# A change to a kernel

A Trainium2 kernel in Tile for eight cores. Each change is traced through the code before it is run; then its result is given, and at the end why.

## The inputs

From the reference program:

~~~python
kernel_name = 'mk_decoder_postln_d1_seqx_r8_ae8476'
~~~

The reference program's inputs, by name, type and shape, before any split over the cores:

~~~text
x: bfloat16 [16, 56, 128]
ctx_1024: bfloat16 [16, 1500, 128]
mask_1x1xSxS2_ff0: bfloat16 [1, 1, 56, 1500]
L0_attn_Wq: bfloat16 [128, 128]
L0_attn_bq: bfloat16 [128]
L0_attn_Wk: bfloat16 [128, 128]
L0_attn_bk: bfloat16 [128]
L0_attn_Wv: bfloat16 [128, 128]
L0_attn_bv: bfloat16 [128]
L0_attn_Wo: bfloat16 [128, 128]
L0_attn_bo: bfloat16 [128]
L0_attn_slopes: bfloat16 [16]
L0_xattn_Wq: bfloat16 [128, 128]
L0_xattn_bq: bfloat16 [128]
L0_xattn_Wk: bfloat16 [128, 128]
L0_xattn_bk: bfloat16 [128]
L0_xattn_Wv: bfloat16 [128, 128]
L0_xattn_bv: bfloat16 [128]
L0_xattn_Wo: bfloat16 [128, 128]
L0_xattn_bo: bfloat16 [128]
L0_ffn_shared_w1: bfloat16 [512, 128]
L0_ffn_shared_b1: bfloat16 [512]
L0_ffn_shared_w2: bfloat16 [128, 512]
L0_ffn_shared_b2: bfloat16 [128]
L0_ffn_router_w: bfloat16 [8, 128]
L0_ffn_router_b: bfloat16 [8]
L0_ffn_spec_w1: bfloat16 [8, 512, 128]
L0_ffn_spec_b1: bfloat16 [8, 512]
L0_ffn_spec_w2: bfloat16 [8, 128, 512]
L0_ffn_spec_b2: bfloat16 [8, 128]
~~~

## The kernel

This version passes the check below. Parts that the changes do not touch are left out, as marked.

~~~python
import math
import ml_dtypes
import numpy as np
import concourse.bass as bass
import concourse.tile as tile
from concourse import mybir
BF = mybir.dt.bfloat16
F32 = mybir.dt.float32
AF = mybir.ActivationFunctionType
ALU = mybir.AluOpType
AX = mybir.AxisListType
NB = 2
Q = 56
TOK = NB * Q
D = 128
KT = 12
KP = 125
SK = 1500
NE = 8
FF = 512
# ... lines 21 to 24 left out
def input_shard_spec():
    return {
        "x": (CORES, None, None),
        "ctx_1024": (CORES, None, None),
        "L0_ffn_spec_w1": (CORES, None, None),
        "L0_ffn_spec_w2": (CORES, None, None),
    }
def _tables():
    p = np.arange(128)
    own = ((p[:, None] % 64) // 8 == np.arange(8)[None, :]).astype(np.float32)
    kpos = np.zeros((128, 64), np.float32)
    lim = np.zeros((128, 2), np.float32)
    for base in (0, 64):
        kpos[base, :Q] = np.arange(Q) - (Q - 1)
        kpos[base + 1, :Q] = np.arange(Q)
        lim[base, 1] = 3e38
        lim[base + 1, 0] = -3e38
    m4 = ((p[:, None] % 32) // 8 == np.arange(4)[None, :]).astype(np.float32)
# ... lines 43 to 48 stand in the diff
    ins = {k: v[tuple(slice(None) for _ in v.shape)] for k, v in ins.items()}
    out = outs[0][:, :, :]
    bt_np = _tables()
    bt_d = nc.inline_tensor(bt_np, name="bt_tab")
    NBT = bt_np.shape[1]
    with (
        tc.sbuf_pool(name="cst", bufs=1) as cst,
        tc.sbuf_pool(name="wrk", bufs=1) as wrk,
        tc.sbuf_pool(name="prob", bufs=3) as prob,
        tc.manual_schedule(),
    ):
        psA_cm = tc.psum_pool(name="psA", bufs=1)
        psA = psA_cm.__enter__()
        def bank(slot, name, dtype=F32):
            return psA.tile([128, 512] if dtype == F32 else [128, 1024], dtype, name=name, tag=f"a{slot}", bufs=1)
        bt = cst.tile([128, NBT], BF, name="bt")
        x_sb = cst.tile([TOK, D], BF, name="x_sb")
        w1 = [cst.tile([128, D], BF, name=f"w1_{i}") for i in range(4)]
        w2 = [cst.tile([128, D], BF, name=f"w2_{i}") for i in range(4)]
        ctxT = [cst.tile([128, SK], BF, name=f"ctxT{b}") for b in range(NB)]
        ctxr = cst.tile([NB * REM, D], BF, name="ctxr")
        bcol = [cst.tile([128, 1], BF, name=f"bcol{i}") for i in range(6)]
        sl = cst.tile([128, 8], BF, name="sl")
        msk = cst.tile([2 * Q, SK // 2], BF, name="msk")
        mskt = cst.tile([128, 2 * KP], BF, name="mskt")
        rtw = cst.tile([NE, D], BF, name="rtw")
        shw1 = cst.tile([128, 4, D], BF, name="shw1")
        shw2 = cst.tile([128, FF], BF, name="shw2")
        spw1 = cst.tile([128, 4, D], BF, name="spw1")
        spw2 = cst.tile([128, FF], BF, name="spw2")
        zrow = cst.tile([128, 3, D], BF, name="zrow")
        b2m = cst.tile([128, D], BF, name="b2m")
        b1r = cst.tile([128, D], BF, name="b1r")
        ones = cst.tile([128, 32], BF, name="ones")
        one0 = cst.tile([128, TOK], BF, name="one0")
        epsc = cst.tile([128, 1], F32, name="epsc")
        mhalf = cst.tile([128, 1], F32, name="mhalf")
        xT = wrk.tile([128, NB, 64], BF, name="xT")
        v1 = wrk.tile([128, 16, NB, 9], BF, name="v1")
        combp = wrk.tile([128, 128], BF, name="combp")
        warmer = cst.tile([128, 512], BF, name="warmer")
        SP.dma_start(out=x_sb[:], in_=ins["x"].rearrange("b q d -> (b q) d"))
        ACT.dma_start(out=bt[:], in_=bt_d[:, :])
        SP.dma_start(out=w1[0][:], in_=ins["L0_attn_Wq"])
        ACT.dma_start(out=w1[1][:], in_=ins["L0_attn_Wk"])
        ACT.preload_act_table_set("natural_log_exp_and_others")
        SP.dma_start(out=w1[2][:], in_=ins["L0_attn_Wv"])
        SP.dma_start(out=w2[1][:], in_=ins["L0_xattn_Wk"])
        SP.dma_start_transpose(out=ctxT[0][:, :SK - REM], in_=ins["ctx_1024"][0, :SK - REM])
        ACT.dma_start(out=w1[3][:], in_=ins["L0_attn_Wo"])
        ACT.dma_start(out=w2[2][:], in_=ins["L0_xattn_Wv"])
        SP.dma_start(out=ctxr[:], in_=ins["ctx_1024"][:, SK - REM:])
        SP.dma_start(out=w2[0][:], in_=ins["L0_xattn_Wq"])
        for h in range(2):
            SP.dma_start(out=msk[Q * h:Q * h + Q], in_=ins["mask_1x1xSxS2_ff0"][0, 0, :, SK // 2 * h:SK // 2 * (h + 1)])
        SP.dma_start(out=spw1[:], in_=ins["L0_ffn_spec_w1"][0].rearrange("(c p) d -> p c d", c=4))
        SP.dma_start(out=spw2[:], in_=ins["L0_ffn_spec_w2"][0])
        SP.dma_start_transpose(out=ctxT[1][:, :SK - REM], in_=ins["ctx_1024"][1, :SK - REM])
        SP.dma_start(out=shw1[:], in_=ins["L0_ffn_shared_w1"].rearrange("(c p) d -> p c d", c=4))
        SP.dma_start(out=shw2[:], in_=ins["L0_ffn_shared_w2"])
        SP.dma_start(out=w2[3][:], in_=ins["L0_xattn_Wo"])
        for r in range(2):
            SP.dma_start(out=mskt[64 * r:64 * r + Q], in_=ins["mask_1x1xSxS2_ff0"][0, 0, :, SK - 2 * KP:])
        def bias_col(i, n):
            POOL.dma_start(out=bcol[i][:], in_=ins[n].unsqueeze(1))
        for r in range(2):
            POOL.dma_start(out=sl[64 * r:64 * r + 64, :],
                           in_=ins["L0_attn_slopes"][8 * r:8 * r + 8].unsqueeze(0).to_broadcast([64, 8]))
# ... lines 117 to 120 left out
        DVE.memset(zrow[:], 0.0)
        POOL.dma_start(out=zrow[0:1, 0], in_=ins["L0_attn_bo"].unsqueeze(0))
        slr = cst.tile([128, 8, Q], BF, name="slr")
        lim = bt[:, 200:202]
        POOL.tensor_scalar(out=slr[:], in0=sl[:].unsqueeze(2).to_broadcast([128, 8, Q]), scalar1=lim[:, 0:1],
# ... lines 126 to 129 left out
        DVE.memset(v1[:], 0.0)
        for b in range(NB):
            DVE.memset(v1[64 * b:64 * b + Q, :, b, 8:9], 1.0)
        DVE.memset(epsc[:], EPS)
        DVE.memset(one0[:], 0.0)
        DVE.memset(one0[0:1, :], 1.0)
        DVE.memset(b1r[:], 0.0)
        DVE.memset(b2m[:], 0.0)
        DVE.memset(combp[:], 0.0)
        DVE.memset(combp[:, 8:9], 1.0)
        DVE.memset(ones[:], 1.0)
        DVE.memset(mhalf[:], -0.5)
        DVE.memset(warmer[:], 0.0)
        POOL.dma_start(out=zrow[0:1, 1], in_=ins["L0_xattn_bo"].unsqueeze(0))
        POOL.dma_start(out=b2m[0:8], in_=ins["L0_ffn_spec_b2"])
        POOL.dma_start(out=b2m[8:9], in_=ins["L0_ffn_shared_b2"].unsqueeze(0))
        POOL.dma_start(out=zrow[0:1, 2, :NE], in_=ins["L0_ffn_router_b"].unsqueeze(0))
        POOL.dma_start(out=rtw[:], in_=ins["L0_ffn_router_w"])
        POOL.dma_start(out=b1r[0:4], in_=ins["L0_ffn_shared_b1"].rearrange("(c p) -> c p", c=4))
        POOL.dma_start(out=b1r[4:36], in_=ins["L0_ffn_spec_b1"].rearrange("e (c p) -> (e c) p", c=4))
        o = 0
        ident = bt[:, o:o + 128]; o += 128
        own8 = bt[:, o:o + 8]; o += 8
        kpos = bt[:, o:o + 64]; o += 64
        lim = bt[:, o:o + 2]; o += 2
        m4 = bt[:, o:o + 4]; o += 4
        eq = bt[:, o:o + Q]; o += Q
        def ln_stats(r, name):
            st = wrk.tile([TOK, 6], F32, name=name + "_st")
            mv = wrk.tile([TOK, 2], F32, name=name + "_mv")
            DVE.bn_stats(out=st[:], in_=r)
            DVE.bn_aggr(out=mv[:], in_=st[:])
            return mv
        def rstd_act(mv, name):
            rs = wrk.tile([TOK, 1], F32, name=name + "_rs")
            lv = wrk.tile([TOK, 1], F32, name=name + "_lv")
            ACT.activation(out=lv[:], in_=mv[:, 1:2], func=AF.Ln, bias=epsc[:TOK, 0:1])
            ACT.activation(out=rs[:], in_=lv[:], func=AF.Exp, scale=-0.5)
            return rs
        def rstd_pool(mv, name):
            rs = wrk.tile([TOK, 1], F32, name=name + "_rs")
            ve = wrk.tile([TOK, 1], F32, name=name + "_ve")
            DVE.tensor_scalar(out=ve[:], in0=mv[:, 1:2], scalar1=EPS, scalar2=None, op0=ALU.add)
            POOL.tensor_tensor(out=rs[:], in0=ve[:], in1=mhalf[:TOK], op=ALU.pow)
            return rs
        def normalise(mv, rs, r, o):
            DVE.tensor_scalar(out=o, in0=r, scalar1=mv[:, 0:1], scalar2=rs[:, 0:1], op0=ALU.subtract, op1=ALU.mult)
        def w_T(slot, w, name, evict):
            pt = bank(slot, name + "_p", BF)
# ... lines 179 to 186 left out
        def q_scale(qps, bias, name):
            qs = wrk.tile([128, TOK], BF, name=name + "_s")
            DVE.tensor_scalar(out=qs[:], in0=qps, scalar1=bias, scalar2=1.0 / math.sqrt(8.0), op0=ALU.add, op1=ALU.mult)
            return qs
        def q_block(qs, b, name):
            t = wrk.tile([128, 8, Q], BF, name=f"{name}_{b}")
            DVE.tensor_tensor(out=t[:], in0=qs[:, Q * b:Q * b + Q].unsqueeze(1).to_broadcast([128, 8, Q]),
                              in1=own[:], op=ALU.mult)
            return t
        def warm(slot, n, w=128):
            scratch = bank(slot, "scratch")
            for _ in range(n):
                PE.matmul(scratch[:, :w], ident, warmer[:, :w], start=True, stop=True)
        own = cst.tile([128, 8, Q], BF, name="own")
        k2 = [cst.tile([128, SK], BF, name=f"k2_{b}") for b in range(NB)]
        v2 = [cst.tile([KP, KT, D], BF, name=f"v2_{b}") for b in range(NB)]
        def keys(slot, b, h, evict):
            t = bank(slot, f"pk2_{b}{h}")
            PE.matmul(t[:, :500], wk2T, ctxT[b][:, 500 * h:500 * h + 500], start=True, stop=True)
            if evict == "act":
                ACT.activation(out=k2[b][:, 500 * h:500 * h + 500], in_=t[:, :500], func=AF.Identity, bias=bcol[3][:, 0:1])
            else:
                DVE.tensor_scalar(out=k2[b][:, 500 * h:500 * h + 500], in0=t[:, :500], scalar1=bcol[3][:, 0:1],
                                  scalar2=None, op0=ALU.add)
        def values_mm(b, h, t):
            for i in range(4):
                k = 4 * h + i
                PE.matmul(t[:KP, 128 * i:128 * i + 128], ctxT[b][:, KP * k:KP * k + KP], wv2T, start=True, stop=True)
        def values_out(b, h, t):
            DVE.tensor_copy(out=v2[b][:, 4 * h:4 * h + 4].rearrange("p t d -> p (t d)"), in_=t[:KP, :])
        px = bank(0, "px", BF)
        PE.transpose(px[:, :TOK], x_sb[:], ident[:TOK, :TOK])
        DVE.tensor_copy(out=xT[:, :, :Q], in_=px[:, :TOK].rearrange("p (b q) -> p b q", b=NB))
        wqT = w_T(1, w1[0], "wqT", by_dve)
        DVE.tensor_copy(out=own[:], in_=own8.unsqueeze(2).to_broadcast([128, 8, Q]))
        wkT = w_T(2, w1[1], "wkT", by_act)
        xTf = xT[:].rearrange("p b q -> p (b q)")
        pq = bank(4, "pq")
        PE.matmul(pq[:, :128], wqT, xTf, start=True, stop=True)
        pk = bank(5, "pk")
        PE.matmul(pk[:, :128], wkT, xTf, start=True, stop=True)
        kT = wrk.tile([128, NB, 64], BF, name="kT")
        qs1 = wrk.tile([128, NB, Q], BF, name="qs1")
        DVE.tensor_scalar(out=qs1[:], in0=pq[:, :128].rearrange("p (b q) -> p b q", b=NB)[:, :, :Q], scalar1=bcol[0][:, 0:1],
                          scalar2=1.0 / math.sqrt(8.0), op0=ALU.add, op1=ALU.mult)
        ACT.activation(out=kT[:].rearrange("p b q -> p (b q)"), in_=pk[:, :128], func=AF.Identity, bias=bcol[1][:, 0:1])
        qs1f = qs1[:].rearrange("p b q -> p (b q)")
        qb1 = [q_block(qs1f, b, "qb1") for b in range(NB)]
        wvT = w_T(3, w1[2], "wvT", by_act)
        s1 = [bank(6 + r, f"s1_{r}") for r in range(2)]
        def self_scores(b):
            for r in range(2):
                PE.matmul(s1[r][64 * b:64 * b + 64, :448], kT[64 * r:64 * r + 64, b],
                          qb1[b][64 * r:64 * r + 64].rearrange("p h q -> p (h q)"), start=True, stop=False)
        self_scores(0)
        pv = bank(0, "pv")
        PE.matmul(pv[:, :D], xTf, wvT, start=True, stop=True)
        self_scores(1)
        for r in range(2):
            for b in range(NB):
                PE.matmul(s1[r][64 * b:64 * b + 64, :448], kpos[64 * r:64 * r + 64, :],
                          slr[64 * r:64 * r + 64].rearrange("p h q -> p (h q)"), start=False, stop=True)
        for b in range(NB):
            DVE.tensor_copy(out=v1[64 * b:64 * b + Q, :, b, 0:8], in_=pv[64 * b:64 * b + Q, :D].rearrange("p (h d) -> p h d", d=8))
        p1 = wrk.tile([128, 2, 8, Q], BF, name="p1")
        for r in range(2):
            ACT.activation(out=p1[:, r].rearrange("p h q -> p (h q)"), in_=s1[r][:, :448], func=AF.Exp)
        wk2T = w_T(1, w2[1], "wk2T", by_dve)
        woT = w_T(2, w1[3], "woT", by_dve)
        prx = bank(3, "prx", BF)
        PE.transpose(prx[:, :NB * REM], ctxr[:], ident[:NB * REM, :NB * REM])
        for b in range(NB):
            DVE.tensor_copy(out=ctxT[b][:, SK - REM:], in_=prx[:, REM * b:REM * b + REM])
        wv2T = w_T(4, w2[2], "wv2T", by_dve)
        wq2T = w_T(0, w2[0], "wq2T", by_dve)
        pn = bank(5, "pn")
        for r in range(2):
            for h in range(8):
                e = 8 * r + h
                PE.matmul(pn[:Q, 18 * e:18 * e + 18], p1[:, r, h], v1[:, e].rearrange("p b n -> p (b n)"), start=True, stop=True)
        pn4 = pn[:Q, :288].rearrange("p (h b n) -> p h b n", h=16, b=NB)
        rd1 = wrk.tile([Q, 16, NB], F32, name="rd1")
        DVE.reciprocal(out=rd1[:], in_=pn4[:, :, :, 8])
        on1 = wrk.tile([Q, NB, 16, 8], BF, name="on1")
        DVE.tensor_tensor(out=on1[:].rearrange("p b h d -> p h b d"), in0=pn4[:, :, :, 0:8],
                          in1=rd1[:].unsqueeze(3).to_broadcast([Q, 16, NB, 8]), op=ALU.mult)
        keys(6, 0, 0, "act")
        keys(7, 0, 1, "act")
        pot = bank(2, "pot", BF)
        for b in range(NB):
            PE.transpose(pot[:, Q * b:Q * b + Q], on1[:, b].rearrange("p h d -> p (h d)"), ident[:Q, :Q])
        oT = wrk.tile([128, TOK], BF, name="oT")
        DVE.tensor_scalar(out=oT[:], in0=pot[:, :TOK], scalar1=bcol[2][:, 0:1], scalar2=None, op0=ALU.add)
        po1 = bank(3, "po1")
        PE.matmul(po1[:TOK, :D], ident[:TOK, :TOK], x_sb[:], start=True, stop=False)
        PE.matmul(po1[:TOK, :D], one0[:], zrow[:, 0], start=False, stop=False)
        keys(1, 0, 2, "act")
        PE.matmul(po1[:TOK, :D], oT[:], woT, start=False, stop=True)
        r1 = po1[:TOK, :D]
        mv1 = ln_stats(r1, "ln1")
        rs1 = rstd_act(mv1, "ln1")
        pm = bank(4, "pm", BF)
        for t in range(KT // 2):
            PE.transpose(pm[:KP, 128 * t:128 * t + 2 * Q], msk[:, KP * t:KP * t + KP], ident[:2 * Q, :2 * Q])
        em = cst.tile([KP, 2, KT // 2, Q], BF, name="em")
        ACT.activation(out=em[:].rearrange("p a t q -> p t a q"),
                       in_=pm[:KP, :768].rearrange("p (t c) -> p t c", t=KT // 2)[:, :, :2 * Q].rearrange("p t (a q) -> p t a q", a=2),
                       func=AF.Exp)
# ... lines 295 to 298 left out
        x1b = wrk.tile([TOK, D], BF, name="x1b")
        normalise(mv1, rs1, r1, x1b[:])
        px1 = bank(0, "px1", BF)
        PE.transpose(px1[:, :TOK], x1b[:], ident[:TOK, :TOK])
        x1T = wrk.tile([128, TOK], BF, name="x1T")
        DVE.tensor_copy(out=x1T[:], in_=px1[:, :TOK])
        keys(5, 1, 0, "act")
        pq2 = bank(1, "pq2")
        PE.matmul(pq2[:, :TOK], wq2T, x1T[:], start=True, stop=True)
        qs2 = q_scale(pq2[:, :TOK], bcol[4][:, 0:1], "qb2")
        qb2 = [q_block(qs2, 0, "qb2")]
        keys(0, 1, 1, "act")
        tv.append(bank(4, "pv2_2"))
        values_mm(0, 2, tv[2])
        warm(2, 3)
        values_out(0, 2, tv[2])
        x1 = wrk.tile([TOK, D], F32, name="x1")
        normalise(mv1, rs1, r1, x1[:])
# ... lines 317 to 322 stand in the diff
        NG = NB * 8
        probs, accs = {}, {}
        def scores(g):
            s2 = psX.tile([128, 3, 512], F32, name=f"s2_{g}", tag="sc", bufs=2)
            folded = g == NG - 1
            for k in range(3):
                u = 3 * g + k
                b, t, r = u // 24, (u % 24) // 2, u % 2
                if k == 0:
                    PE.matmul(s2[:, k, :256], ident, warmer[:, :256], start=True, stop=True)
                if folded:
                    PE.matmul(s2[:KP, k, :448], mskc[64 * r:64 * r + Q, KP * (t - KT + 2):KP * (t - KT + 2) + KP],
                              eqr[64 * r:64 * r + Q].rearrange("p h q -> p (h q)"), start=True, stop=False)
                PE.matmul(s2[:KP, k, :448], k2[b][64 * r:64 * r + 64, KP * t:KP * t + KP],
                          qb2[b][64 * r:64 * r + 64].rearrange("p h q -> p (h q)"), start=not folded, stop=True)
            p2 = prob.tile([KP, 3, 448], BF, name="p2", bufs=6)
            ACT.activation(out=p2[:], in_=s2[:KP, :, :448], func=AF.Exp)
            probs[g] = p2
        def masked(g):
# ... lines 342 to 344 left out
            p3 = prob.tile([KP, 3, 448], BF, name="p3", bufs=7)
            k = 0
            while k < 3:
# ... lines 348 to 350 left out
                DVE.tensor_tensor(out=p3[:, k:k + n].rearrange("p r (h q) -> p (r h) q", q=Q),
                                  in0=p2[:, k:k + n].rearrange("p r (h q) -> p (r h) q", q=Q),
                                  in1=em[:, t].unsqueeze(1).to_broadcast([KP, 8 * n, Q]), op=ALU.mult)
                k += n
            probs[g] = p3
        def pv_tile(b, t):
            if t == 0:
                accs[b] = psX.tile([128, 512], F32, name=f"a2_{b}", tag="sm", bufs=2)
            acc = accs[b]
            us = [24 * b + 2 * t + r for r in range(2)]
            ps = [probs[u // 3][:, u % 3] for u in us]
            for i in range(2):
                for g in range(4):
                    cs = slice((g % 2) * 224, (g % 2) * 224 + 224)
                    lhs = v2[b][:, t, 32 * g:32 * g + 32] if i == 0 else ones[:KP, :32]
                    PE.matmul(acc[32 * g:32 * g + 32, 224 * i:224 * i + 224], lhs, ps[g // 2][:, cs],
                              start=(t == 0 and i == 0), stop=(t == KT - 1), skip_group_check=True)
        own_w = cst.tile([128, 2 * FF], BF, name="own_w")
# ... lines 369 to 374 stand in the diff
        cc = cc_cm.__enter__()
        recv_w, recv_y = cc.sems
        late = {}
        def spare(name, dtype=F32):
            return psX.tile([128, 512] if dtype == F32 else [128, 1024], dtype, name=name, tag="sm", bufs=2)
        def expert_T(a, c2, dst, nm):
            pt = spare("pt_" + nm, BF)
            for c in range(4):
                PE.transpose(pt[:, 128 * c:128 * c + 128], a[:, c], ident)
                PE.transpose(pt[:, FF + 128 * c:FF + 128 * c + 128], c2[:, 128 * c:128 * c + 128], ident)
            DVE.tensor_copy(out=dst[:], in_=pt[:])
        def late_values(b, h):
            t = spare(f"pvl_{b}{h}")
            values_mm(b, h, t)
            values_out(b, h, t)
        def late_keys(b, h):
            t = spare(f"pkl_{b}{h}")
            PE.matmul(t[:, :500], wk2T, ctxT[b][:, 500 * h:500 * h + 500], start=True, stop=True)
            DVE.tensor_scalar(out=k2[b][:, 500 * h:500 * h + 500], in0=t[:, :500], scalar1=bcol[3][:, 0:1],
                              scalar2=None, op0=ALU.add)
        def small_weights():
            pt = spare("pt_w", BF)
            PE.transpose(pt[:, :NE], rtw[:], ident[:NE, :NE])
            PE.transpose(pt[:, 128:256], w2[3][:], ident)
            late["w"] = t = cst.tile([128, 256], BF, name="rt_wo2")
            DVE.tensor_copy(out=t[:, :NE], in_=pt[:, :NE])
            DVE.tensor_copy(out=t[:, 128:], in_=pt[:, 128:256])
            m4f = cst.tile([128, 4], F32, name="m4f")
            DVE.tensor_copy(out=m4f[:], in_=m4)
            late["wm"] = w2m = cst.tile([128, 4, D], BF, name="w2m")
            for j in range(4):
                POOL.tensor_scalar(out=w2m[:, j], in0=t[:, 128:], scalar1=m4f[:, j:j + 1], scalar2=1.0,
                                   op0=ALU.mult, op1=ALU.mult)
        bv2 = cst.tile([128, TOK], BF, name="bv2")
        POOL.tensor_copy(out=bv2[:], in_=bcol[5][:].to_broadcast([128, TOK]))
        eqr = cst.tile([128, 8, Q], BF, name="eqr")
# ... lines 411 to 416 stand in the diff
            elif g == 1:
                expert_T(spw1, spw2, own_w, "sp")
                late["inc_w"] = cc.remote_dma_broadcast_einops(all_w[:], own_w[:], remote_sem=recv_w,
                                                               repeat="R p f -> S p R f")
                for e in range(9):
                    POOL.tensor_copy(out=band[:, 4 * e:4 * e + 4],
                                     in_=ident[:, 4 * e:4 * e + 4].unsqueeze(2).to_broadcast([128, 4, TOK]))
            elif g == 2:
                qb2.append(q_block(qs2, 1, "qb2"))
            elif g in (3, 4, 5):
# ... lines 427 to 432 stand in the diff
                for r in range(2):
                    DVE.tensor_scalar(out=mskc[64 * r:64 * r + Q], in0=mskt[64 * r:64 * r + Q], scalar1=-3e38,
                                      scalar2=None, op0=ALU.max)
        rd2 = [wrk.tile([128, 224], F32, name=f"rd2_{b}") for b in range(NB)]
        def scale_rows(b):
            DVE.tensor_tensor(out=un2[:, :, b], in0=accs[b][:, 0:224].rearrange("p (j q) -> p j q", j=4),
                              in1=rd2[b][:].rearrange("p (j q) -> p j q", j=4), op=ALU.mult)
        scores(0)
        scores(1)
        for g in range(NG):
            if g + 2 < NG:
                scores(g + 2)
            after(g)
            if g == 0:
                masked(0)
            if g + 1 < NG:
                masked(g + 1)
            if g >= 2:
                lo = 3 * (g - 2) // 2
                for u in range(lo, 3 * (g - 1) // 2):
                    pv_tile(u // KT, u % KT)
            if 9 <= g < 13:
                c = g - 9
# ... lines 456 to 579 stand in the diff
~~~

## The check

Each version is built for the chip and then run in the instruction-level simulator with its race detector on. The run must end, and the outputs must be finite and agree with the reference within bounds. A version can fail by a data race, a semaphore race, a deadlock, NaN or inf, wrong values, a read of memory that it has not written, or a refusal by the build. The simulator fills memory that was never written with NaN and refuses most reads of bytes that still belong to an earlier tile. Tile gives a tile its slot at its first write; tiles of one tag take their slots in the order in which the code first writes them, while other ready work may be reordered; a deadlock over slots is found when the kernel is built.

## Change 1, to the kernel above

~~~diff
--- before.py
+++ after.py
@@ -43,6 +43,8 @@
     eq = (p[:, None] % 64 == np.arange(Q)[None, :]).astype(np.float32)
     bt = np.concatenate([np.eye(128, dtype=np.float32), own, kpos, lim, m4, eq], axis=1)
     return bt.astype(ml_dtypes.bfloat16)
+LO, HI = 1e-25, 1e20
+CHECKED = 2 * (2 * Q * (SK // 2) + 2 * 128 * 224 + Q * 32)
 def kernel(tc, ins, outs):
     nc = tc.nc
     PE, DVE, ACT, POOL, SP = nc.tensor, nc.vector, nc.scalar, nc.gpsimd, nc.sync
@@ -317,6 +319,118 @@
         for h in range(2):
             values_out(0, h, tv[h])
         psA_cm.__exit__(None, None, None)
+        def finish(r2, sfx, fast):
+            mv2 = ln_stats(r2, "ln2" + sfx)
+            rs2 = rstd_act(mv2, "ln2" + sfx)
+            ACT.preload_act_table(AF.Gelu_apprx_tanh)
+            psF_cm = tc.psum_pool(name="psF" + sfx, bufs=1, reuse_waits="tile" if fast else "pool")
+            psF = psF_cm.__enter__()
+            def small(name, dtype=F32):
+                return psF.tile([128, 512] if dtype == F32 else [128, 1024], dtype, name=name, tag="sm", bufs=2)
+            groups = [[0], [1, 2], [3, 4], [5, 6], [7], [8]]
+            hp = {}
+            def h_bias(k):
+                hp[k] = psF.tile([128, 2, 512], F32, name=f"ph{k}", tag="h", bufs=3)
+                for i, e in enumerate(groups[k]):
+                    PE.matmul(hp[k][:, i, :448], b1r[:], band[:, 4 * e:4 * e + 4].rearrange("p c t -> p (c t)"),
+                              start=True, stop=False, skip_group_check=True)
+            def weights(e):
+                return sh_w[:] if e == 0 else all_w[:, e - 1]
+            def expert_h(k):
+                n = len(groups[k])
+                for i, e in enumerate(groups[k]):
+                    for c in range(4):
+                        PE.matmul(hp[k][:, i, TOK * c:TOK * c + TOK], weights(e)[:, 128 * c:128 * c + 128], x2T[:, 0],
+                                  start=False, stop=(c == 3), skip_group_check=True)
+                hg = wrk.tile([128, 2, 4, TOK], BF, name="hg" + sfx, bufs=4)
+                ACT.activation(out=hg[:, :n].rearrange("p n c t -> p n (c t)"), in_=hp[k][:, :n, :448], func=AF.Gelu_apprx_tanh)
+                return hg
+            def expert_y(k, hg):
+                py = small(f"py{k}")
+                for i, e in enumerate(groups[k]):
+                    ys = py[:TOK, D * i:D * i + D]
+                    for c in range(4):
+                        PE.matmul(ys, hg[:, i, c], weights(e)[:, FF + 128 * c:FF + 128 * c + 128],
+                                  start=(c == 0), stop=(c == 3 and e > 0))
+                    if e == 0:
+                        PE.matmul(ys, combT[:], b2m[:], start=False, stop=True)
+                for i, e in enumerate(groups[k]):
+                    ys = py[:TOK, D * i:D * i + D]
+                    if e == 0:
+                        DVE.tensor_tensor(out=accm[:], in0=ys, in1=x2[:], op=ALU.add)
+                    else:
+                        DVE.scalar_tensor_tensor(out=accm[:], in0=ys, scalar=comb[:, e - 1:e], in1=accm[:],
+                                                 op0=ALU.mult, op1=ALU.add)
+            for k in range(3):
+                h_bias(k)
+            x2b = wrk.tile([TOK, D], BF, name="x2b" + sfx)
+            normalise(mv2, rs2, r2, x2b[:])
+            px2 = small("px2", BF)
+            PE.transpose(px2[:, :TOK], x2b[:], ident[:TOK, :TOK])
+            x2T = wrk.tile([128, 2, TOK], BF, name="x2T" + sfx)
+            DVE.tensor_copy(out=x2T[:, 0], in_=px2[:, :TOK])
+            x2 = wrk.tile([TOK, D], F32, name="x2" + sfx)
+            normalise(mv2, rs2, r2, x2[:])
+            x2l = wrk.tile([TOK, D], BF, name="x2l" + sfx)
+            DVE.tensor_tensor(out=x2l[:], in0=x2[:], in1=x2b[:], op=ALU.subtract)
+            hgs = {0: expert_h(0)}
+            if fast:
+                cc.wait_inc(recv_w, late["inc_w"], acquire=[all_w[:]])
+            px3 = small("px3", BF)
+            PE.transpose(px3[:, :TOK], x2l[:], ident[:TOK, :TOK])
+            DVE.tensor_copy(out=x2T[:, 1], in_=px3[:, :TOK])
+            hgs[1] = expert_h(1)
+            plg = small("plg")
+            PE.matmul(plg[:TOK, :NE], one0[:], zrow[:, 2, :NE], start=True, stop=False)
+            for i in range(2):
+                PE.matmul(plg[:TOK, :NE], x2T[:, i], rtT, start=False, stop=(i == 1))
+            lg = wrk.tile([TOK, NE], F32, name="lg" + sfx)
+            DVE.tensor_copy(out=lg[:], in_=plg[:TOK, :NE])
+            top = wrk.tile([TOK, 8], F32, name="top" + sfx)
+            DVE.max(out=top[:], in_=lg[:])
+            hm = wrk.tile([TOK, 1], F32, name="hm" + sfx)
+            DVE.tensor_scalar(out=hm[:], in0=top[:, 0:1], scalar1=top[:, 1:2], scalar2=-0.5, op0=ALU.add, op1=ALU.mult)
+            th = wrk.tile([TOK, NE], F32, name="th" + sfx)
+            ACT.activation(out=th[:], in_=lg[:], func=AF.Tanh, bias=hm[:, 0:1])
+            DVE.memset(top[:, 2:8], 3e38)
+            rep = wrk.tile([TOK, NE], F32, name="rep" + sfx)
+            DVE.match_replace(out=rep[:], in_to_replace=top[:], in_values=lg[:], imm_value=3e38)
+            selm = wrk.tile([TOK, NE], F32, name="selm" + sfx)
+            DVE.tensor_scalar(out=selm[:], in0=rep[:], scalar1=3e38, scalar2=0.5, op0=ALU.is_equal, op1=ALU.mult)
+            comb = wrk.tile([TOK, NE], F32, name="comb" + sfx)
+            DVE.scalar_tensor_tensor(out=comb[:], in0=th[:], scalar=1.0, in1=selm[:], op0=ALU.add, op1=ALU.mult)
+            DVE.tensor_copy(out=combp[:TOK, 0:NE], in_=comb[:])
+            hgs[2] = expert_h(2)
+            h_bias(3)
+            pct = small("pct", BF)
+            PE.transpose(pct[:, :TOK], combp[:TOK], ident[:TOK, :TOK])
+            combT = wrk.tile([128, TOK], BF, name="combT" + sfx)
+            DVE.tensor_copy(out=combT[:], in_=pct[:, :TOK])
+            accm = wrk.tile([TOK, D], F32, name="accm" + sfx)
+            hgs[3] = expert_h(3)
+            expert_y(0, hgs[0])
+            expert_y(1, hgs[1])
+            h_bias(4)
+            hgs[4] = expert_h(4)
+            expert_y(2, hgs[2])
+            h_bias(5)
+            hgs[5] = expert_h(5)
+            flag = check_sum(small("pflag")) if fast else None
+            for k in range(3, 6):
+                expert_y(k, hgs[k])
+            mv3 = ln_stats(accm[:], "ln3" + sfx)
+            rs3 = rstd_pool(mv3, "ln3" + sfx)
+            normalise(mv3, rs3, accm[:], yb[:])
+            psF_cm.__exit__(None, None, None)
+            return flag
+        def project(po, xb, xl, un, ready):
+            PE.matmul(po[:TOK, :D], one0[:], zrow[:, 1], start=True, stop=False)
+            PE.matmul(po[:TOK, :D], bv2[:], wo2T, start=False, stop=False)
+            for t in (xb, xl):
+                PE.matmul(po[:TOK, :D], ident[:TOK, :TOK], t[:], start=False, stop=False)
+            ready()
+            for j in range(4):
+                PE.matmul(po[:TOK, :D], un[:, j].rearrange("p b q -> p (b q)"), w2m[:, j], start=False, stop=(j == 3))
         psX_cm = tc.psum_pool(name="psX", bufs=1, reuse_waits="tile")
         psX = psX_cm.__enter__()
         un2 = wrk.tile([128, 4, NB, Q], BF, name="un2")
@@ -369,6 +483,7 @@
         sh_w = cst.tile([128, 2 * FF], BF, name="sh_w")
         all_w = cst.tile([128, NE, 2 * FF], BF, name="all_w")
         ally = wrk.tile([TOK, 8, D], BF, name="ally")
+        yb = wrk.tile([TOK, D], BF, name="yb")
         DVE.tensor_copy(out=all_w[0:1, 0, 0:1], in_=ctxT[0][0:1, 0:1])
         DVE.tensor_copy(out=all_w[0:1, 0, 0:1], in_=ctxT[1][0:1, 0:1])
         cc_cm = tc.collective(replica_groups=GROUPS, shared_outs=[all_w[:], ally[:]], sems=2)
@@ -411,6 +526,30 @@
         POOL.tensor_copy(out=eqr[:], in_=eq.unsqueeze(1).to_broadcast([128, 8, Q]))
         band = cst.tile([128, 36, TOK], BF, name="band")
         mskc = cst.tile([128, 2 * KP], BF, name="mskc")
+        good = [wrk.tile([128, w], BF, name=f"good{i}") for i, w in enumerate((SK // 2, 224, 224, 32))]
+        tmp = [wrk.tile([128, w], BF, name=f"tmp{i}") for i, w in enumerate((SK // 2, 224, 224, 32))]
+        def count(i, x, tests):
+            p, w = x.shape
+            g, a = good[i][:p, :w], tmp[i][:p, :w]
+            for k, (v, op) in enumerate(tests):
+                POOL.tensor_scalar(out=a if k else g, in0=x, scalar1=v, scalar2=1.0, op0=op, op1=ALU.mult)
+                if k:
+                    POOL.tensor_tensor(out=g, in0=g, in1=a, op=ALU.add)
+        def check_mask():
+            count(0, msk[:], ((20.0, ALU.is_le), (-40.0, ALU.is_ge), (-1000.0, ALU.is_le)))
+        def check_rows(i, rd):
+            count(i, rd, ((HI, ALU.is_le), (LO, ALU.is_ge)))
+        def check_sum(t):
+            h = SK // 4
+            ops = [(good[0][:2 * Q, :h], 2 * Q, h), (good[0][:2 * Q, h:], 2 * Q, h), (good[1][:], 128, 224),
+                   (good[2][:], 128, 224), (good[3][:Q], Q, 32)]
+            for i, (g, p, w) in enumerate(ops):
+                PE.matmul(t[:32, :w], ones[:p, :32], g, start=(i == 0), stop=(i == len(ops) - 1), skip_group_check=True)
+            tot = wrk.tile([1, 1], F32, name="tot")
+            DVE.tensor_reduce(out=tot[:], in_=t[0:1, :h], axis=AX.X, op=ALU.add)
+            flag = wrk.tile([1, 1], mybir.dt.int32, name="flag")
+            DVE.tensor_scalar(out=flag[:], in0=tot[:], scalar1=-1.0, scalar2=float(CHECKED), op0=ALU.mult, op1=ALU.add)
+            return flag
         def after(g):
             if g == 0:
                 late_keys(1, 2)
@@ -427,6 +566,11 @@
                 late_values(1, g - 3)
             elif g == 6:
                 small_weights()
+                x1l = wrk.tile([TOK, D], BF, name="x1l")
+                DVE.tensor_tensor(out=x1l[:], in0=x1[:], in1=x1b[:], op=ALU.subtract)
+                late["x1l"] = x1l
+                check_mask()
+                check_rows(3, rd1[:].rearrange("p h b -> p (h b)"))
             elif g == 7:
                 expert_T(shw1, shw2, sh_w, "sh")
             elif g == 12:
@@ -456,124 +600,160 @@
                 DVE.reciprocal(out=rd2[0][:, 56 * c:56 * c + 56], in_=accs[0][:, 224 + 56 * c:224 + 56 * c + 56])
                 if g == 12:
                     scale_rows(0)
+                    check_rows(1, rd2[0][:])
         for u in range(3 * (NG - 2) // 2, 3 * NG // 2):
             pv_tile(u // KT, u % KT)
         ld2 = wrk.tile([128, 224], F32, name="ld2")
         ACT.activation(out=ld2[:], in_=accs[1][:, 224:448], func=AF.Ln)
         ACT.activation(out=rd2[1][:], in_=ld2[:], func=AF.Exp, scale=-1.0)
-        scale_rows(1)
+        po2 = psX.tile([128, 512], F32, name="po2", tag="sm", bufs=2)
         wo2T, rtT, w2m = late["w"][:, 128:], late["w"][:, :NE], late["wm"]
-        inc_w = late["inc_w"]
-        po2 = psX.tile([128, 512], F32, name="po2", tag="sm", bufs=2)
-        PE.matmul(po2[:TOK, :D], one0[:], zrow[:, 1], start=True, stop=False)
-        PE.matmul(po2[:TOK, :D], bv2[:], wo2T, start=False, stop=False)
-        for j in range(4):
-            PE.matmul(po2[:TOK, :D], un2[:, j].rearrange("p b q -> p (b q)"), w2m[:, j], start=False, stop=(j == 3))
-        r2 = wrk.tile([TOK, D], F32, name="r2")
-        DVE.tensor_tensor(out=r2[:], in0=po2[:TOK, :D], in1=x1[:], op=ALU.add)
-        mv2 = ln_stats(r2[:], "ln2")
-        rs2 = rstd_act(mv2, "ln2")
-        ACT.preload_act_table(AF.Gelu_apprx_tanh)
+        project(po2, x1b, late["x1l"], un2, lambda: scale_rows(1))
+        check_rows(2, rd2[1][:])
         psX_cm.__exit__(None, None, None)
-        psF_cm = tc.psum_pool(name="psF", bufs=1, reuse_waits="tile")
-        psF = psF_cm.__enter__()
-        def small(name, dtype=F32):
-            return psF.tile([128, 512] if dtype == F32 else [128, 1024], dtype, name=name, tag="sm", bufs=2)
-        groups = [[0], [1, 2], [3, 4], [5, 6], [7], [8]]
-        hp = {}
-        def h_bias(k):
-            hp[k] = psF.tile([128, 2, 512], F32, name=f"ph{k}", tag="h", bufs=3)
-            for i, e in enumerate(groups[k]):
-                PE.matmul(hp[k][:, i, :448], b1r[:], band[:, 4 * e:4 * e + 4].rearrange("p c t -> p (c t)"),
-                          start=True, stop=False, skip_group_check=True)
-        def weights(e):
-            return sh_w[:] if e == 0 else all_w[:, e - 1]
-        def expert_h(k):
-            n = len(groups[k])
-            for i, e in enumerate(groups[k]):
-                for c in range(4):
-                    PE.matmul(hp[k][:, i, TOK * c:TOK * c + TOK], weights(e)[:, 128 * c:128 * c + 128], x2T[:, 0],
-                              start=False, stop=(c == 3), skip_group_check=True)
-            hg = wrk.tile([128, 2, 4, TOK], BF, name="hg", bufs=4)
-            ACT.activation(out=hg[:, :n].rearrange("p n c t -> p n (c t)"), in_=hp[k][:, :n, :448], func=AF.Gelu_apprx_tanh)
-            return hg
-        def expert_y(k, hg):
-            py = small(f"py{k}")
-            for i, e in enumerate(groups[k]):
-                ys = py[:TOK, D * i:D * i + D]
-                for c in range(4):
-                    PE.matmul(ys, hg[:, i, c], weights(e)[:, FF + 128 * c:FF + 128 * c + 128],
-                              start=(c == 0), stop=(c == 3 and e > 0))
-                if e == 0:
-                    PE.matmul(ys, combT[:], b2m[:], start=False, stop=True)
-            for i, e in enumerate(groups[k]):
-                ys = py[:TOK, D * i:D * i + D]
-                if e == 0:
-                    DVE.tensor_tensor(out=accm[:], in0=ys, in1=x2[:], op=ALU.add)
-                else:
-                    DVE.scalar_tensor_tensor(out=accm[:], in0=ys, scalar=comb[:, e - 1:e], in1=accm[:],
-                                             op0=ALU.mult, op1=ALU.add)
-        for k in range(3):
-            h_bias(k)
-        x2b = wrk.tile([TOK, D], BF, name="x2b")
-        normalise(mv2, rs2, r2[:], x2b[:])
-        px2 = small("px2", BF)
-        PE.transpose(px2[:, :TOK], x2b[:], ident[:TOK, :TOK])
-        x2T = wrk.tile([128, 2, TOK], BF, name="x2T")
-        DVE.tensor_copy(out=x2T[:, 0], in_=px2[:, :TOK])
-        x2 = wrk.tile([TOK, D], F32, name="x2")
-        normalise(mv2, rs2, r2[:], x2[:])
-        x2l = wrk.tile([TOK, D], BF, name="x2l")
-        DVE.tensor_tensor(out=x2l[:], in0=x2[:], in1=x2b[:], op=ALU.subtract)
-        hgs = {0: expert_h(0)}
-        cc.wait_inc(recv_w, inc_w, acquire=[all_w[:]])
-        px3 = small("px3", BF)
-        PE.transpose(px3[:, :TOK], x2l[:], ident[:TOK, :TOK])
-        DVE.tensor_copy(out=x2T[:, 1], in_=px3[:, :TOK])
-        hgs[1] = expert_h(1)
-        plg = small("plg")
-        PE.matmul(plg[:TOK, :NE], one0[:], zrow[:, 2, :NE], start=True, stop=False)
-        for i in range(2):
-            PE.matmul(plg[:TOK, :NE], x2T[:, i], rtT, start=False, stop=(i == 1))
-        lg = wrk.tile([TOK, NE], F32, name="lg")
-        DVE.tensor_copy(out=lg[:], in_=plg[:TOK, :NE])
-        top = wrk.tile([TOK, 8], F32, name="top")
-        DVE.max(out=top[:], in_=lg[:])
-        hm = wrk.tile([TOK, 1], F32, name="hm")
-        DVE.tensor_scalar(out=hm[:], in0=top[:, 0:1], scalar1=top[:, 1:2], scalar2=-0.5, op0=ALU.add, op1=ALU.mult)
-        th = wrk.tile([TOK, NE], F32, name="th")
-        ACT.activation(out=th[:], in_=lg[:], func=AF.Tanh, bias=hm[:, 0:1])
-        DVE.memset(top[:, 2:8], 3e38)
-        rep = wrk.tile([TOK, NE], F32, name="rep")
-        DVE.match_replace(out=rep[:], in_to_replace=top[:], in_values=lg[:], imm_value=3e38)
-        selm = wrk.tile([TOK, NE], F32, name="selm")
-        DVE.tensor_scalar(out=selm[:], in0=rep[:], scalar1=3e38, scalar2=0.5, op0=ALU.is_equal, op1=ALU.mult)
-        comb = wrk.tile([TOK, NE], F32, name="comb")
-        DVE.scalar_tensor_tensor(out=comb[:], in0=th[:], scalar=1.0, in1=selm[:], op0=ALU.add, op1=ALU.mult)
-        DVE.tensor_copy(out=combp[:TOK, 0:NE], in_=comb[:])
-        hgs[2] = expert_h(2)
-        h_bias(3)
-        pct = small("pct", BF)
-        PE.transpose(pct[:, :TOK], combp[:TOK], ident[:TOK, :TOK])
-        combT = wrk.tile([128, TOK], BF, name="combT")
-        DVE.tensor_copy(out=combT[:], in_=pct[:, :TOK])
-        accm = wrk.tile([TOK, D], F32, name="accm")
-        hgs[3] = expert_h(3)
-        expert_y(0, hgs[0])
-        expert_y(1, hgs[1])
-        h_bias(4)
-        hgs[4] = expert_h(4)
-        expert_y(2, hgs[2])
-        h_bias(5)
-        hgs[5] = expert_h(5)
-        for k in range(3, 6):
-            expert_y(k, hgs[k])
-        mv3 = ln_stats(accm[:], "ln3")
-        rs3 = rstd_pool(mv3, "ln3")
-        yb = wrk.tile([TOK, D], BF, name="yb")
-        normalise(mv3, rs3, accm[:], yb[:])
+        def with_maximum():
+            psB_cm = tc.psum_pool(name="psB", bufs=8)
+            psB = psB_cm.__enter__()
+            def pb(name, dtype=F32):
+                return psB.tile([128, 512] if dtype == F32 else [128, 1024], dtype, name=name, tag="b", bufs=8)
+            mskf = wrk.tile([128, SK], BF, name="mskf")
+            identf = wrk.tile([128, 128], F32, name="identf")
+            DVE.tensor_copy(out=identf[:], in_=ident)
+            rows = wrk.tile([128, 128], BF, name="rows")
+            DVE.memset(rows[:], 0.0)
+            shift = wrk.tile([128, NB, 896], BF, name="shift")
+            DVE.memset(shift[:], 0.0)
+            for r in range(2):
+                DVE.memset(rows[64 * r:64 * r + 3], 1.0)
+                SP.dma_start(out=mskf[64 * r:64 * r + Q], in_=ins["mask_1x1xSxS2_ff0"][0, 0])
+                DVE.tensor_scalar(out=mskf[64 * r:64 * r + Q], in0=mskf[64 * r:64 * r + Q], scalar1=-3e38,
+                                  scalar2=None, op0=ALU.max)
+            def set_shift(mx, p, parts, nm):
+                pt = [pb(f"pt{nm}{i}") for i in range(2)]
+                for j in range(7):
+                    PE.transpose(pt[j // 4][:, 128 * (j % 4):128 * (j % 4) + p], mx[:, 128 * j:128 * j + 128], identf[:p, :p])
+                for b, (lo, hi) in parts.items():
+                    m7 = wrk.tile([128, 7], F32, name=f"m7{nm}{b}")
+                    for i, n in ((0, 4), (1, 3)):
+                        DVE.tensor_reduce(out=m7[:, 4 * i:4 * i + n], axis=AX.X, op=ALU.max,
+                                          in_=pt[i][:, :].rearrange("p (j k) -> p j k", k=128)[:, :n, lo:hi])
+                    DVE.tensor_scalar(out=m7[:], in0=m7[:], scalar1=-1.0, scalar2=None, op0=ALU.mult)
+                    pieces = wrk.tile([128, 3, 7], BF, name=f"pieces{nm}{b}")
+                    for i in range(3):
+                        DVE.tensor_copy(out=pieces[:, i], in_=m7[:])
+                        if i < 2:
+                            DVE.tensor_tensor(out=m7[:], in0=m7[:], in1=pieces[:, i], op=ALU.subtract)
+                    pr = pb(f"pr{nm}{b}", BF)
+                    PE.transpose(pr[:21, :128], pieces[:].rearrange("p i j -> p (i j)"), ident)
+                    flat = wrk.tile([21, 128], BF, name=f"flat{nm}{b}")
+                    DVE.tensor_copy(out=flat[:], in_=pr[:21, :128])
+                    for r in range(2):
+                        for i in range(3):
+                            SP.dma_start(out=shift[64 * r + i:64 * r + i + 1, b].rearrange("o (j k) -> o j k", j=7),
+                                         in_=flat[7 * i:7 * i + 7].unsqueeze(0))
+            def self_f(name, last):
+                s = [pb(f"{name}{r}") for r in range(2)]
+                for r in range(2):
+                    for b in range(NB):
+                        PE.matmul(s[r][64 * b:64 * b + 64, :448], kT[64 * r:64 * r + 64, b],
+                                  qb1[b][64 * r:64 * r + 64].rearrange("p h q -> p (h q)"), start=True, stop=False)
+                        PE.matmul(s[r][64 * b:64 * b + 64, :448], kpos[64 * r:64 * r + 64, :],
+                                  slr[64 * r:64 * r + 64].rearrange("p h q -> p (h q)"), start=False, stop=not last)
+                        if last:
+                            PE.matmul(s[r][64 * b:64 * b + 64, :448], rows[64 * r:64 * r + 64, :64],
+                                      shift[64 * r:64 * r + 64, b, 448 * r:448 * r + 448], start=False, stop=True)
+                return s
+            s = self_f("sa", False)
+            mxs = wrk.tile([128, 2, 448], F32, name="mxs")
+            for r in range(2):
+                DVE.tensor_copy(out=mxs[:, r], in_=s[r][:, :448])
+            set_shift(mxs[:].rearrange("p r c -> p (r c)"), 128, {b: (64 * b, 64 * b + Q) for b in range(NB)}, "s")
+            s = self_f("sb", True)
+            pf = wrk.tile([128, 2, 8, Q], BF, name="pf")
+            for r in range(2):
+                ACT.activation(out=pf[:, r].rearrange("p h q -> p (h q)"), in_=s[r][:, :448], func=AF.Exp)
+            pn = pb("pnf")
+            for e in range(16):
+                PE.matmul(pn[:Q, 18 * e:18 * e + 18], pf[:, e // 8, e % 8], v1[:, e].rearrange("p b n -> p (b n)"),
+                          start=True, stop=True)
+            pn4 = pn[:Q, :288].rearrange("p (h b n) -> p h b n", h=16, b=NB)
+            rdf = wrk.tile([Q, 16, NB], F32, name="rdf")
+            DVE.reciprocal(out=rdf[:], in_=pn4[:, :, :, 8])
+            onf = wrk.tile([Q, NB, 16, 8], BF, name="onf")
+            DVE.tensor_tensor(out=onf[:].rearrange("p b h d -> p h b d"), in0=pn4[:, :, :, 0:8],
+                              in1=rdf[:].unsqueeze(3).to_broadcast([Q, 16, NB, 8]), op=ALU.mult)
+            pot = pb("potf", BF)
+            for b in range(NB):
+                PE.transpose(pot[:, Q * b:Q * b + Q], onf[:, b].rearrange("p h d -> p (h d)"), ident[:Q, :Q])
+            oTf = wrk.tile([128, TOK], BF, name="oTf")
+            DVE.tensor_scalar(out=oTf[:], in0=pot[:, :TOK], scalar1=bcol[2][:, 0:1], scalar2=None, op0=ALU.add)
+            po = pb("pof")
+            PE.matmul(po[:TOK, :D], ident[:TOK, :TOK], x_sb[:], start=True, stop=False)
+            PE.matmul(po[:TOK, :D], one0[:], zrow[:, 0], start=False, stop=False)
+            PE.matmul(po[:TOK, :D], oTf[:], woT, start=False, stop=True)
+            mv = ln_stats(po[:TOK, :D], "ln1f")
+            rs = rstd_act(mv, "ln1f")
+            xb, xl = (wrk.tile([TOK, D], BF, name=n) for n in ("x1bf", "x1lf"))
+            xf = wrk.tile([TOK, D], F32, name="x1f")
+            normalise(mv, rs, po[:TOK, :D], xb[:])
+            normalise(mv, rs, po[:TOK, :D], xf[:])
+            DVE.tensor_tensor(out=xl[:], in0=xf[:], in1=xb[:], op=ALU.subtract)
+            pxf = pb("pxf", BF)
+            PE.transpose(pxf[:, :TOK], xb[:], ident[:TOK, :TOK])
+            xTf = wrk.tile([128, TOK], BF, name="xTf")
+            DVE.tensor_copy(out=xTf[:], in_=pxf[:, :TOK])
+            pqf = pb("pqf")
+            PE.matmul(pqf[:, :TOK], wq2T, xTf[:], start=True, stop=True)
+            qsf = q_scale(pqf[:, :TOK], bcol[4][:, 0:1], "qf")
+            qbf = [q_block(qsf, b, "qbf") for b in range(NB)]
+            unf = wrk.tile([128, 4, NB, Q], BF, name="unf")
+            def cross_f(b, t, r, last):
+                s = pb(f"sc{b}{t}{r}{last}")
+                PE.matmul(s[:KP, :448], k2[b][64 * r:64 * r + 64, KP * t:KP * t + KP],
+                          qbf[b][64 * r:64 * r + 64].rearrange("p h q -> p (h q)"), start=True, stop=False)
+                PE.matmul(s[:KP, :448], mskf[64 * r:64 * r + Q, KP * t:KP * t + KP],
+                          eqr[64 * r:64 * r + Q].rearrange("p h q -> p (h q)"), start=False, stop=not last)
+                if last:
+                    PE.matmul(s[:KP, :448], rows[64 * r:64 * r + 64, :KP],
+                              shift[64 * r:64 * r + 64, b, 448 * r:448 * r + 448], start=False, stop=True)
+                return s
+            for b in range(NB):
+                mx = wrk.tile([KP, 2, 448], F32, name=f"mx{b}")
+                for t in range(KT):
+                    for r in range(2):
+                        s = cross_f(b, t, r, False)
+                        if t == 0:
+                            DVE.tensor_copy(out=mx[:, r], in_=s[:KP, :448])
+                        else:
+                            DVE.tensor_tensor(out=mx[:, r], in0=s[:KP, :448], in1=mx[:, r], op=ALU.max)
+                set_shift(mx[:].rearrange("p r c -> p (r c)"), KP, {b: (0, KP)}, "c")
+                acc = pb(f"accf{b}")
+                for t in range(KT):
+                    pc = prob.tile([KP, 2, 448], BF, name="pcf", bufs=2)
+                    for r in range(2):
+                        s = cross_f(b, t, r, True)
+                        ACT.activation(out=pc[:, r], in_=s[:KP, :448], func=AF.Exp)
+                    for i in range(2):
+                        for g in range(4):
+                            cs = slice((g % 2) * 224, (g % 2) * 224 + 224)
+                            lhs = v2[b][:, t, 32 * g:32 * g + 32] if i == 0 else ones[:KP, :32]
+                            PE.matmul(acc[32 * g:32 * g + 32, 224 * i:224 * i + 224], lhs, pc[:, g // 2, cs],
+                                      start=(t == 0 and i == 0), stop=(t == KT - 1), skip_group_check=True)
+                rdc = wrk.tile([128, 224], F32, name=f"rdc{b}")
+                DVE.reciprocal(out=rdc[:], in_=acc[:, 224:448])
+                DVE.tensor_tensor(out=unf[:, :, b], in0=acc[:, 0:224].rearrange("p (j q) -> p j q", j=4),
+                                  in1=rdc[:].rearrange("p (j q) -> p j q", j=4), op=ALU.mult)
+            po2f = pb("po2f")
+            project(po2f, xb, xl, unf, lambda: None)
+            r2f = wrk.tile([TOK, D], F32, name="r2f")
+            DVE.tensor_copy(out=r2f[:], in_=po2f[:TOK, :D])
+            psB_cm.__exit__(None, None, None)
+            finish(r2f[:], "_f", False)
+        flag = finish(po2[:TOK, :D], "", True)
+        bad = nc.values_load(flag[0:1, 0:1], min_val=0, max_val=CHECKED)
+        with tc.If(bad > -1):
+            with_maximum()
         inc_y = cc.remote_dma_broadcast_einops(ally[:], yb[:], remote_sem=recv_y, repeat="R p f -> S p R f")
         cc.wait_inc(recv_y, inc_y, acquire=[ally[:]])
         cc_cm.__exit__(None, None, None)
         SP.dma_start(out=out.rearrange("b q d -> (b q) d").rearrange("(r t) d -> t r d", r=8), in_=ally[:])
-        psF_cm.__exit__(None, None, None)
~~~

### Trace

1. The hunks, in order.
   - Constants `LO, HI, CHECKED`.
   - `finish(r2, sfx, fast)` wraps the old feed-forward tail. It opens `psF` (tag "h" 3 x 2 banks, tag "sm" 2 banks) and takes `r2` as an argument.
   - `project` sums the residual in PSUM through `x1b` and `x1l`.
   - `yb` moves up to the other `wrk` tiles.
   - `good`, `tmp`, `count`, `check_mask` and `check_rows` run on POOL, and `check_sum` adds five matmuls into `pflag`.
   - `after(6)` adds `x1l` and two checks; g == 12 adds one check.
   - The tail writes `po2`, closes psX and calls `finish(po2[:TOK, :D], "", True)`. It then loads `flag` and runs `with_maximum()` under `tc.If(bad > -1)`. That block has pool `psB` (8 banks) and DMAs into `mskf` and `shift`.

2. The branch. `values_load(..., min_val=0, ...)` makes `bad > -1` true for every legal flag, so the fallback always runs and rewrites `yb`. The fast path runs first. Both must be sound, and the output is the fallback's.

3. The flag's range. CHECKED = 2 * (112*750 + 2*128*224 + 56*32) = 2 * (84000 + 57344 + 1792) = 286272. Each mask entry scores 2 if it lies in [-40, 20] or is at most -1000. Each row entry scores at most 2. The matmuls use widths 375, 375, 224, 224, 32 with K of 112, 112, 128, 128, 56. Only the first has `start=True`, and it covers all 375 columns read later. The sum is an integer below 2^24, so `flag` is exact. A mask entry scores at most 2, since <= -1000 excludes >= -40. The flag stays in 0..CHECKED.

4. POOL's operands: `msk`, `rd1`, `rd2[0]`, `rd2[1]` are SBUF, so GpSimd touches no PSUM. Each `good[i]` is written whole over the rows read: `[:112]`, 128, 128, `[:Q]`. `rd1` and `msk` exist before g = 6; `rd2[1]` is written by ACT before `check_rows(2, ...)`.

5. `project`. `x1l` is written at g = 6 from `x1` and `x1b`. `bv2`, `wo2T` and `w2m` come from the setup code and `small_weights`. `wo2T` and `w2m` are bound in the enclosing body before `project` is called. `scale_rows(1)` is traced before the `un2` matmuls that read it. It reads the second accumulator while PE writes `po2`; both are tag "sm" with two slots, hence two banks. One start is followed by accumulating matmuls over the same 112 x 128 region, the last with `stop=(j == 3)`.

6. Does `po2` survive? `psX_cm.__exit__` comes before `finish` reads it in `ln_stats` and in both `normalise` calls. Tag "sm" in psX is first written in the order pkl_12, pt_sp, a2_0 (g = 2), pvl_10..12, pt_w, pt_sh, a2_1 (g = 10), po2. With a2_1 still live, po2 holds the slot a2_0 had. psF's "h" takes six banks and "sm" two, likely laid out as psX's "sc" and "sm". The "h" writes therefore miss po2.

7. The next writer in "sm" is `px2`. It is copied by DVE before `normalise(mv2, rs2, r2, x2[:])` reads po2 again. If px2 were given po2's bank, its transpose would wait for that later DVE read, which itself stands behind the copy of px2: a cycle. If px2 takes the other bank, only a2_1's readers matter. Those are the Ln and `scale_rows(1)`, both finished by then. The later tile px3 is first written after x2's normalise is traced, so it may reuse po2's bank. Which slot a fresh pool gives first, and whether a read after the pool's exit is accepted, no printed line decides. This stays open as the main risk of the fast path.

8. Other tail waits. `cc.wait_inc(recv_w, late["inc_w"], ...)` runs once, in the fast call. The fallback reads `all_w` afterwards. `yb` is sent after the If, so the rewrite precedes the send.

9. `psB`: eight one-bank slots. In traced order only a few need be live at a time, such as `accf` with two scores, or the `set_shift` tiles (pt 0, pt 1, pr). `acc` for b = 0 is read before b = 1 needs the space. psB closes before `psF_f` opens, and `r2f` is an SBUF copy.

10. `set_shift`, first trip "s": `mxs` is 128 x 896, giving seven fp32 transposes, four into pt[0] and three into pt[1]. The reduce reads columns 0..55 or 64..119, all written. For "c", p = 125 and the reduce reads 0..124, all written. `m7` is split into three bf16 pieces, transposed to 21 rows and put in `flat`. Rows 7i..7i+6 go to one partition of `shift`.

11. Is that DMA legal? Its source is `flat[7 * i:7 * i + 7].unsqueeze(0)`, shape [1, 7, 128], with the partition step behind a size-1 leading dim. The Trainium skill warns that a non-leading SBUF dim which steps partitions is mis-addressed by the DMA queues. Whether the size-1 dim is dropped before lowering is not printed; if it is, dim 0 is the seven partitions and the copy is right. Finite shift errors would cancel in the softmax, since a shift is common to all keys of a column; unwritten bytes would not.

12. The remaining fallback operands. `rows` has ones in three rows per half and zeros elsewhere; `shift` is zeroed whole, so K = 64 reads nothing unwritten. `mskf` is read at rows 64r..64r+55, written by DMA and clipped at -3e38, so 0 * value stays finite. In `cross_f` the last trip t = 11 takes columns 1375..1499 of 1500. `unf` is filled for both b before `project`. `hg_f` and the other suffixed tiles are separate. The SBUF growth is a few tens of KiB; the full total cannot be formed with lines left out.

13. Weighing. The arithmetic, shapes, flag range and ordering hold. The riskiest new access is the second `normalise` read of po2 after psX is closed, safe if px2 takes the other "sm" bank. The next is the `flat` DMA. Neither is shown to fail by a printed line. The forecast is a narrow pass; a slot cycle between po2 and px2 would be the first alternative.

Verdict before the run: it passes the check (chance of passing: 54 in 100).

### Result

The version deadlocked.

~~~text
concourse.bass_interp.DeadlockException: Deadlock detected!
Core 0, ins I-856, BassTilePoolBoundary (release boundary of pool psX) from kernel.py::613 deadlocked waiting for instruction I-884, InstTensorScalarPtr from kernel.py::178 to complete in instruction I-856
Core 0, ins I-856, BassTilePoolBoundary (release boundary of pool psX) from kernel.py::613 deadlocked waiting for instruction I-2300, BassTileRelease from test.py::544 to start in instruction I-856
Core 0, ins I-866, BassTilePoolBoundary (alloc boundary of pool psF) from kernel.py::327 deadlocked waiting for instruction I-856, BassTilePoolBoundary (release boundary of pool psX) from kernel.py::613 to start in instruction I-866
Core 0, ins I-870, InstMatmult from kernel.py::335 deadlocked waiting for instruction I-866, BassTilePoolBoundary (alloc boundary of pool psF) from kernel.py::327 to complete in instruction I-870
Core 0, ins I-872, InstMatmult from kernel.py::335 deadlocked waiting for instruction I-866, BassTilePoolBoundary (alloc boundary of pool psF) from kernel.py::327 to complete in instruction I-872
Core 0, ins I-872, InstMatmult from kernel.py::335 deadlocked waiting for instruction I-870, InstMatmult from kernel.py::335 to start in instruction I-872
Core 0, ins I-873, InstMatmult from kernel.py::335 deadlocked waiting for instruction I-872, InstMatmult from kernel.py::335 to start in instruction I-873
Core 0, ins I-873, InstMatmult from kernel.py::335 deadlocked waiting for instruction I-870, InstMatmult fro
~~~

## Trying a fix

Steps 6 and 7 left this open: `po2` is read after psX's exit. I-856, psX's release, waits for I-884, a `normalise` instruction from line 178, likely the one for `x2`, behind the copy of `px2`; that needs psF, whose I-866 waits for I-856. `po2` must leave PSUM before the exit.

~~~diff
--- before.py
+++ after.py
@@ -611,4 +611,6 @@
         project(po2, x1b, late["x1l"], un2, lambda: scale_rows(1))
         check_rows(2, rd2[1][:])
+        r2 = wrk.tile([TOK, D], F32, name="r2")
+        DVE.tensor_copy(out=r2[:], in_=po2[:TOK, :D])
         psX_cm.__exit__(None, None, None)
         def with_maximum():
@@ -750,5 +752,5 @@
             psB_cm.__exit__(None, None, None)
             finish(r2f[:], "_f", False)
-        flag = finish(po2[:TOK, :D], "", True)
+        flag = finish(r2[:], "", True)
         bad = nc.values_load(flag[0:1, 0:1], min_val=0, max_val=CHECKED)
         with tc.If(bad > -1):
~~~

The last read of `po2` becomes a DVE copy traced before psX closes, depending on nothing in psF, so the release can complete; `r2f` already follows this form. `r2` costs 512 bytes per partition and `project` still sums the residual in PSUM. The remaining risk is what the deadlock hid: the always-taken fallback, its tiles allocated under `tc.If`, and the `flat` DMA with its size-1 leading dim. The repair itself looks firm, the fallback less so. Chance of passing: 73 in 100.

The patched version was refused by the build.

~~~text
ValueError: I-1112: neuron-cc cannot compile the DMA traced at kernel.py:654. Its source access pattern on flats0_1110 is [[1, 1], [56, 16], [1, 56]] ([step, count] in elements, after Bass reshaped it to match the other side), starting at element 0. Dim 0 has a step of 1, but dim 0 on SB visits partitions, which are 128 elements apart in this tensor. To stay inside one partition, make that partition dim 0 with a count of 1 and put the steps in later dims, for example tile[p : p + 1, :].rearrange("o (a b) -> o a b", b=...). To visit several partitions, step a multiple of 128 elements, or issue one DMA for each step of dim 0.
~~~

### A second try, on top of the first

The first fault is gone: no deadlock is reported, and a build refusal that it hid now shows. It names a DMA whose source is `flats0`, the tile that `set_shift` makes for trip "s" and b = 0. This is the copy that step 11 doubted. `flat[7 * i:7 * i + 7].unsqueeze(0)` puts a new dim of count 1 and step 1 in front of the seven partitions. Its 7 x 128 = 896 elements then become 16 runs of 56 behind that dim, while partitions of `flat` lie 128 elements apart. The destination is a single partition of `shift`, so seven partitions cannot stay dim 0 on both sides either. The repair can give each source partition its own DMA, as the message proposes: row 7i + j to columns 128j up to 128j + 128. All four calls of this copy, trips "s" and "c", share the line.

~~~diff
--- before.py
+++ after.py
@@ -652,6 +652,7 @@
                     for r in range(2):
                         for i in range(3):
-                            SP.dma_start(out=shift[64 * r + i:64 * r + i + 1, b].rearrange("o (j k) -> o j k", j=7),
-                                         in_=flat[7 * i:7 * i + 7].unsqueeze(0))
+                            for j in range(7):
+                                SP.dma_start(out=shift[64 * r + i:64 * r + i + 1, b, 128 * j:128 * j + 128],
+                                             in_=flat[7 * i + j:7 * i + j + 1, :])
             def self_f(name, last):
                 s = [pb(f"{name}{r}") for r in range(2)]
~~~

Each transfer now has one source partition, one destination partition and 128 contiguous elements on both sides, so no dim but the first touches partitions. The seven pieces cover the same 896 columns once. The count grows to 42 DMAs per batch and trip, 168 in all, each tracked against the matmuls that read `shift`. What remains is the rest of the fallback, which has not yet run: values through the shifted softmax and the waits inside `tc.If`. Chance of passing: 72 in 100.

The patched version passed the check.

The last try's pass confirms both edits together. The patch cures both faults for the check; the patched version was not run on a chip. The output compared is the fallback's, so the fast path's `yb` values stay untested. It adds one DVE copy and turns 24 DMAs into 168. "All four calls of this copy" is false: `set_shift` is called three times, makes four `flat` tiles and traces the copy 24 times.

## Why change 1 failed

For the deadlock, the message shows the deciding rule at work: the alloc boundary of a pool that lies on an earlier pool's bytes waits for that pool's release boundary, which waits for the last access to its tiles. The printed part of the message does not show the way back from I-884 to psF; the code gives it: `normalise(mv2, rs2, r2, x2[:])` stands on DVE behind the copy of `px2`, whose transpose needs psF. Before the change, the `tensor_tensor` into `r2` made the last read of `po2` ahead of `psX_cm.__exit__`, and later work read the SBUF result.

The refusal has its own rule, given by its message: on the SBUF side of a DMA, dim 0 visits partitions, so its step must be a whole number of the tensor's rows unless its count is 1 and the later dims stay inside that partition. The Trainium skill's page on DMA says likewise that partitions come from dim 0 alone. The printed parts of the earlier kernel have no such SBUF-to-SBUF copy; the change brought this one in with `set_shift`.

On a chip. The build stops while the instructions are being ordered, so no program exists and nothing reaches a chip.

The trace in hindsight. Step 7 went wrong. It found the right tail, a `po2` read that "stands behind the copy of px2: a cycle", but made it depend on whether px2 received po2's bank. Step 6 prepared this with "The "h" writes therefore miss po2": disjoint banks were taken to be enough. `psF` was opened with `reuse_waits="tile"`, and its boundary still waited. The first blocked writers are the `h_bias` matmuls, not px2. Step 13 repeated the error: it said that the ordering holds and called the second `normalise` read of `po2` "safe if px2 takes the other "sm" bank", but that read closes the loop whichever "sm" bank px2 takes.

The printed code gave the warning. Before the change, `po2` was read only in the sum into `r2`, ahead of the exit, and `normalise(mv1, rs1, r1, x1[:])` likewise precedes `psA_cm.__exit__`. The change moved reads across an exit and put later-pool work between them.

Step 11 named the right doubt about the `flat` DMA and left it open; step 13 ranked it second. The first try's run settled it: with the deadlock gone, the build refused that source. The patched version's pass bears out the copy from one partition at a time. The counts in step 3 hold.

To carry over. When a change moves a read of a PSUM tile past its pool's exit, check whether that read stands, in its engine's order or through its data, behind work that needs the next pool: psF's boundary waited here for psX's release boundary, not for a single tile's bank. Check which SBUF copy a change removes when it passes a PSUM slice in its place. In a DMA, check too that `unsqueeze` does not push an SBUF tile's partitions behind dim 0.
